# A change to a kernel

A Trainium2 kernel in raw Bass. Each change is traced through the code before it is run; then its result is given, and at the end why.

## The inputs

From the reference program:

~~~python
kernel_name = 'mk_xattn_ffn_d1_seqx_r8_88a702'
~~~

The reference program's inputs, by name, type and shape:

~~~text
x: float32 [1, 1024, 128]
ctx_1024: float32 [1, 6404, 128]
L0_xattn_Wq: float32 [128, 128]
L0_xattn_bq: float32 [128]
L0_xattn_Wk: float32 [128, 128]
L0_xattn_bk: float32 [128]
L0_xattn_Wv: float32 [128, 128]
L0_xattn_bv: float32 [128]
L0_xattn_Wo: float32 [128, 128]
L0_xattn_bo: float32 [128]
L0_ffn_ln1_w: float32 [128]
L0_ffn_ln1_b: float32 [128]
L0_ffn_ln2_w: float32 [128]
L0_ffn_ln2_b: float32 [128]
L0_ffn_Wqkv: float32 [128, 384]
L0_ffn_bqkv: float32 [384]
L0_ffn_Wo: float32 [128, 128]
L0_ffn_bo: float32 [128]
L0_ffn_gate_W: float32 [128, 8]
L0_ffn_fc1_w: float32 [8, 512, 128]
L0_ffn_fc1_b: float32 [8, 512]
L0_ffn_fc2_w: float32 [8, 128, 512]
L0_ffn_fc2_b: float32 [8, 128]
~~~

## The kernel

This version passes the check below. Parts that the changes do not touch are left out, as marked.

~~~python
from contextlib import ExitStack
import numpy as np
import concourse.bass as bass
from concourse import mybir
F32 = mybir.dt.float32
BF16 = mybir.dt.bfloat16
U32 = mybir.dt.uint32
ALU = mybir.AluOpType
ACT = mybir.ActivationFunctionType
AX = mybir.AxisListType
P = 128
D = 128
H, HD = 16, 8
N = 1024
NB = N // P
SK = 6404
KT = SK // P
TAIL = SK - KT * P
SKP = KT * P + 32
HG = 4
NG = H // HG
QH = 512
NHALF = N // QH
UNITS = NG * NHALF
QB = QH // P
PARTS = 3
PROD = PARTS * PARTS * HD
ROWS1 = 96
ROWS2 = ROWS1 + PARTS
VC = HD + 1
STEP = 3
TURNS = (KT - 2) // STEP
MCH = TURNS + 1
MK = SK // MCH
MW = SK - (MCH - 1) * MK
CW = 512
CHUNKS = -(-SK // CW)
VG = -(-KT // 4)
E, F, FC = 8, 512, 4
SCALE = float(np.float32(1.0) / np.sqrt(np.float32(HD)))
EPS = 1e-5
TILES = HG * QB
SLOTS = 4
AHEAD = 2
SPU = 1 + HG * KT
APU = 1 + KT
ORDER = ((0, "max", 1, "max", 2, "max", "values", "max", 3, "max"),
# ... lines 48 to 51 left out
def with_output(step):
    return 1 if 2 <= step < UNITS else 0
def first_use(step):
    n = AHEAD
    for s in range(step):
        n += TILES * MCH + with_output(s) + 1 - (AHEAD if s == UNITS - 1 else 0)
    return n
def loop_use(step):
    return first_use(step) + with_output(step) + TILES - AHEAD
def tile_use(u, t):
    if t < AHEAD:
        return t if u == 0 else maxima_use(u - 1) - AHEAD + t
    return first_use(u) + t - AHEAD if t < 2 * AHEAD else loop_use(u) - TILES + t
def maxima_use(step):
    return first_use(step + 1) - 1
def output_use(u):
    return first_use(u + 2) + AHEAD if u + 2 < UNITS else first_use(UNITS) + u + 2 - UNITS
def kts2(half):
    return (half + 1) * QB
def cols2(half, kt):
    return max(0, kt - half * QB) * P
def order2():
    HANDOVER = 200
# ... lines 75 to 107 left out
        half = u % NHALF
# ... lines 109 to 146 left out
def build(nc, A):
    ctx = ExitStack()
    with ctx:
        def sb(name, shape, dt=F32):
            return ctx.enter_context(nc.sbuf_tensor(name, shape, dt))
        def sem(name):
            return ctx.enter_context(nc.semaphore(name))
        ps = ctx.enter_context(nc.psum_tensor("ps", [P, 8, 512], F32))
        ACC = 7
        score_bank = lambda n: 4 + n % 3
        kparts = nc.dram_tensor("kparts", [PARTS, P, SKP], BF16, kind="Internal").ap()
        qparts = nc.dram_tensor("qparts", [PARTS, P, N], BF16, kind="Internal").ap()
        k2parts = nc.dram_tensor("k2parts", [PARTS, P, N], BF16, kind="Internal").ap()
        q2parts = nc.dram_tensor("q2parts", [PARTS, P, N], BF16, kind="Internal").ap()
        KS = sb("KS", [P, 2, HG * SKP], BF16)
        keys = [KS[:, p, :].rearrange("r (h n) -> r h n", h=HG) for p in range(2)]
        ctxT = KS[:, 1, 0:2 * SK].bitcast(F32)
# ... lines 164 to 170 left out
        QU = sb("QU", [P, 3, HG, QH], BF16)
        V = sb("V", [P, KT, H, VC])
        V2 = V[:, :, :, :].rearrange("k t h c -> k (t h c)")[:, 0:NB * H * VC].rearrange(
            "k (t h c) -> k t h c", t=NB, h=H)
        VTAIL = sb("VTAIL", [P, NG, P])
        VST = sb("VST", [P, STEP, HG, 32])
        PR = sb("PR", [P, STEP, HG, QH])
        PRf = PR[:, :, :, :].rearrange("k a h q -> k (a h q)")
        PTAIL = sb("PTAIL", [P, QH])
        OA = sb("OA", [P, QH])
        OX = sb("OX", [P, NB, D])
        X = sb("X", [P, NB, D])
        Z = sb("Z", [P, NB, D])
        NX = sb("NX", [P, NB, D])
        XT = sb("XT", [P, N])
        PM = sb("PM", [P, HG, QB, MCH])
        C32 = sb("C32", [P, HG, QB])
        C3 = sb("C3", [P, HG, QB, PARTS], BF16)
        RD = sb("RD", [P, QB, HG])
# ... lines 190 to 201 left out
        wq, wk, wv, wo, wo2 = (sb(n, [P, D]) for n in ("wq", "wk", "wv", "wo", "wo2"))
        wqkv = sb("wqkv", [P, 3 * D])
        gw = sb("gw", [P, E])
        cols = sb("cols", [P, 4])
# ... lines 206 to 215 left out
        QUf = QU[:, :, :, :].rearrange("r a h n -> r (a h n)")
        gT = QUf[0:E, 0:2 * N].bitcast(F32)
        gT3 = QUf[0:PARTS * E, 2 * N:3 * N]
        kf = PRf[:, 0:2 * CW].rearrange("p (a n) -> p a n", a=2)
        kr = PRf[:, 2 * CW:4 * CW].rearrange("p (a n) -> p a n", a=2)
        qf = PRf[:, 4 * CW:4 * CW + N]
        qr = PRf[:, 4 * CW + N:4 * CW + 2 * N]
        s0 = 4 * CW + 2 * N
        q3 = PRf[:, s0:s0 + PARTS * N // 2].bitcast(BF16).rearrange("p (j n) -> p j n", j=PARTS)
        K3 = KS[:, 1, 2 * SK:2 * SK + 2 * PARTS * CW].rearrange("p (a j n) -> p a j n", a=2, j=PARTS)
        k2f, k2r = PRf[:, 0:N], PRf[:, N:2 * N]
        v0 = NB * H * VC
        k23 = V[:, :, :, :].rearrange("k t h c -> k (t h c)")[:, v0:v0 + PARTS * N // 2].bitcast(BF16).rearrange(
            "p (j n) -> p j n", j=PARTS)
        ctx_in = [sem(f"ctx_in{c}") for c in range(CHUNKS)]
        names = """x_in wkv_in wq_in par_in const_in late_in pad_in
            kstored0 kstored1 qstored keys_in0 keys_in1 qu_in0 qu_in1 qu_in2 zrows_in
            k_proj k_f32 k_p1 k_r1 k_p2 k_p3 v_proj v_out ones_set
            ln_var ln_sqrt xn_ready xt_psum xt_ready q_proj q_f32 q_p1 q_r1 q_p2 q_p3
            p1_ready p1_free max_parts shift_rows shift_rows2 shift2_rows s_ready exp_done av_done acc_copied
            vst_ready ox_ready chain
# ... lines 237 to 240 left out
            dg_ready gt_psum gt_ready h_psum h_gelu g_psum h_gated h_used yt_copied
            yo_psum out_ready out_done""".split()
        S = {n: sem(n) for n in names}
        kstored = [S["kstored0"], S["kstored1"]]
        keys_in = [S["keys_in0"], S["keys_in1"]]
        qu_in = [S["qu_in0"], S["qu_in1"], S["qu_in2"]]
        cwidth = lambda c: min(CW, SK - c * CW)
        PLAN = [("k", 0), ("k", 1), ("k", 2), ("q", 0)]
        PLAN += [x for n in range(VG) for x in ([("k", n + 3)] if n + 3 < CHUNKS else []) + [("v", n)]]
        PLAN += [("vt", 0)]
        BASE1 = output_use(UNITS - 1) + 1 + SLOTS - 2
        READY2 = 1 - (SLOTS - 2)
        SBASE2 = [SPU * UNITS]
# ... lines 254 to 259 left out
        def _(sp):
            def put(dst, src, s):
                sp.dma_start(dst, src).then_inc(s, 16)
            put(wk[:, :], A["Wk"], S["wkv_in"])
            put(cols[:, :], A["cols"], S["wkv_in"])
            put(X[:, :, :], A["x"].rearrange("a (b p) d -> p (a b) d", p=P), S["x_in"])
            for c in range(CHUNKS):
                a, w = c * CW, cwidth(c)
                put(ctxT[:, a:a + w], A["ctxT"][:, a:a + w], ctx_in[c])
                if c == 0:
                    put(ident[:, :], A["ident"], S["const_in"])
                    put(wq[:, :], A["Wq"], S["wq_in"])
                    put(wv[:, :], A["Wv"], S["wq_in"])
# ... lines 273 to 275 left out
                S["keys_in0"])
            put(QU[PROD:ROWS1, :, :, :].rearrange("r a h n -> r (a h n)"), A["zrows"], S["zrows_in"])
            put(identb[:, :], A["identb"], S["const_in"])
            for kind, c in PLAN:
                if kind == "k":
                    sp.wait_ge(S["k_p3"], c + 1)
                    a, w = c * CW, cwidth(c)
                    put(kparts[:, :, a:a + w].rearrange("j p n -> p j n"), K3[:, c % 2, :, 0:w], kstored[c % 2])
                if kind == "q":
                    sp.wait_ge(S["q_p3"], 1)
                    put(qparts.rearrange("j p n -> p j n"), q3, S["qstored"])
            def stage_queries(u):
                g, half = divmod(u, NHALF)
                src = qparts[:, :, half * QH:(half + 1) * QH].rearrange("j (h d) n -> j d h n", d=HD)
                for j in range(PARTS):
                    for i in range(PARTS):
                        r = (PARTS * j + i) * HD
                        put(QU[r:r + HD, u % 3, :, :], src[i, :, g * HG:(g + 1) * HG, :], qu_in[u % 3])
            def stage_keys(g):
                src = kparts.rearrange("j (h d) n -> j d h n", d=HD)
                for j in range(PARTS):
                    for i in range(PARTS):
                        r = (PARTS * j + i) * HD
                        put(keys[g % 2][r:r + HD, :, :], src[j, :, g * HG:(g + 1) * HG, :], keys_in[g % 2])
            sp.wait_ge(S["qstored"], 16)
            stage_queries(0)
            sp.wait_ge(kstored[0], 16 * ((CHUNKS + 1) // 2))
            sp.wait_ge(kstored[1], 16 * (CHUNKS // 2))
            sp.wait_ge(S["pad_in"], 16)
            stage_keys(0)
            stage_queries(1)
            stage_queries(2)
            for n in ("bo", "l1w", "l1b", "l2w", "l2b", "bv2", "bo2"):
# ... lines 309 to 312 left out
            put(sel[:, :, :], A["sel"], S["late_in"])
            sp.wait_ge(S["av_done"], 1)
            put(keys[1][PROD:ROWS2, :, :], A["padrows"][:, None, :].to_broadcast([ROWS2 - PROD, HG, SKP]),
                S["keys_in1"])
            stage_keys(1)
            for u in range(UNITS):
                sp.wait_ge(S["av_done"], 1 + APU * (u + 1))
                if u + 3 < UNITS:
                    stage_queries(u + 3)
# ... lines 322 to 326 left out
            put(k2s[PROD:ROWS2, :, :], A["padrows"][:, None, 0:N].to_broadcast([ROWS2 - PROD, H, N]), S["k2_in"])
            sp.wait_ge(S["q2_p3"], 1)
            put(q2parts.rearrange("j p n -> p j n"), q3, S["q2stored"])
            sp.wait_ge(S["k2_p3"], 1)
            put(k2parts.rearrange("j p n -> p j n"), k23, S["k2stored"])
            sp.wait_ge(S["q2stored"], 16)
            srcq = q2parts.rearrange("j (h d) n -> j d h n", d=HD)
            srck = k2parts.rearrange("j (h d) n -> j d h n", d=HD)
            for j in range(PARTS):
                for i in range(PARTS):
                    r = (PARTS * j + i) * HD
                    put(q2s[r:r + HD, :, :], srcq[i], S["q2_in"])
            sp.wait_ge(S["k2stored"], 16)
            for j in range(PARTS):
                for i in range(PARTS):
                    r = (PARTS * j + i) * HD
                    put(k2s[r:r + HD, :, :], srck[j], S["k2_in"])
            for half in range(NHALF):
                sp.wait_ge(S["out_ready"], half + 1)
                put(A["out"].rearrange("a (b p) d -> p (a b) d", p=P)[:, half * QB:(half + 1) * QB, :],
                    NX[:, half * QB:(half + 1) * QB, :], S["out_done"])
            sp.wait_ge(S["out_done"], 16 * NHALF)
        @block.gpsimd
        def _(pool):
            pool.memset(V[:, :, :, HD:VC], 1.0).then_inc(S["ones_set"], 1)
            pool.memset(VTAIL[:, :, :], 0.0).then_inc(S["ones_set"], 1)
            pool.memset(VST[:, :, :, :], 0.0).then_inc(S["ones_set"], 1)
            pool.wait_ge(S["ones_set"], 3)
            for h in range(HG):
                pool.memset(VTAIL[32 * h:32 * h + TAIL, :, 32 * h + HD:32 * h + VC], 1.0).then_inc(S["ones_set"], 1)
            pool.wait_ge(S["ones_set"], 3 + HG)
            pool.wait_ge(S["v_out"], VG)
            def stage(u, kt, slot):
                if u or not (isinstance(kt, int) and kt < STEP):
                    pool.wait_ge(S["av_done"], APU * u + kt - 1)
                g = u // NHALF
                pool.tensor_copy(VST[:, slot, :, 0:VC], V[:, bass.ds(kt, 1), g * HG:(g + 1) * HG, :]
                                 .rearrange("k a h c -> k (a h) c")).then_inc(S["vst_ready"], 1)
            for u in range(UNITS):
                stage(u, 0, 0)
                stage(u, 1, 1)
                with pool.Fori(0, TURNS) as i:
                    for j in range(STEP):
                        stage(u, i * STEP + (j + 2), (j + 2) % STEP)
            pool.wait_ge(S["v2_out"], 1)
            pool.memset(V2[:, :, :, HD:VC], 1.0).then_inc(S["ones_set"], 1)
        @block.scalar
        def _(act):
            def ln_sqrt(n):
                act.wait_ge(S["ln_var"], n)
                act.activation(sd[:, :], ve[:, :], ACT.Sqrt).then_inc(S["ln_sqrt"], 1)
            act.wait_ge(S["wkv_in"], 32)
            ln_sqrt(1)
            for kind, c in PLAN:
                if kind == "k":
                    w = cwidth(c)
                    act.wait_ge(S["k_proj"], c + 1)
                    if c >= 2:
                        act.wait_ge(S["k_r1"], c - 1)
                    act.activation(kf[:, c % 2, 0:w], ps[:, score_bank(c), 0:w], ACT.Identity,
                                   bias=cols[:, 1:2]).then_inc(S["k_f32"], 1)
                    act.wait_ge(S["k_f32"], c + 1)
                    if c >= 2:
                        act.wait_ge(kstored[c % 2], 16 * (c // 2))
                    act.activation(K3[:, c % 2, 0, 0:w], kf[:, c % 2, 0:w], ACT.Copy).then_inc(S["k_p1"], 1)
                    act.wait_ge(S["k_r1"], c + 1)
                    act.activation(K3[:, c % 2, 1, 0:w], kr[:, c % 2, 0:w], ACT.Copy).then_inc(S["k_p2"], 1)
                if kind == "q":
                    for half in range(NHALF):
                        q = slice(half * QH, (half + 1) * QH)
                        act.wait_ge(S["q_f32"], half + 1)
                        act.activation(q3[:, 0, q], qf[:, q], ACT.Copy).then_inc(S["q_p1"], 1)
                    for half in range(NHALF):
                        q = slice(half * QH, (half + 1) * QH)
                        act.wait_ge(S["q_r1"], half + 1)
                        act.activation(q3[:, 1, q], qr[:, q], ACT.Copy).then_inc(S["q_p2"], 1)
            def exp_tile(n, dst, src):
                act.wait_ge(S["s_ready"], n + 1)
                act.activation(dst, src, ACT.Exp).then_inc(S["exp_done"], 1)
            def exp_keys(u, kt, slot):
                if u or not (isinstance(kt, int) and kt < STEP):
                    act.wait_ge(S["av_done"], APU * u + kt - 1)
                for h in range(HG):
                    first = isinstance(kt, int) and kt == 0
                    n = h if first else 1 + HG * kt + h
                    bank = score_bank(h if first else 1 + HG * slot + h)
                    exp_tile(SPU * u + n, PR[:, slot, h, :], ps[:, bank, :])
            def shift_rows(u, dst, bank):
                for h in (0, 1):
                    act.activation(dst[:, h, :], ps[32 * h:32 * h + PARTS, bank, :], ACT.Copy)\
                       .then_inc(S["shift_rows"], 1)
            for step in range(UNITS + 1):
# ... lines 419 to 432 left out
                if u >= 0:
                    act.wait_ge(S["av_done"], 1 + APU * (u + 1))
                    if u:
                        act.wait_ge(S["p1_free"], output_use(u - 1) + 1 + SLOTS)
                    act.activation(OA[:, :], ps[:, ACC, :], ACT.Copy).then_inc(S["acc_copied"], 1)
            act.wait_ge(S["ot_psum"], 2)
            act.activation(XT[:, QH:N], ps[:, 1, :], ACT.Copy).then_inc(S["ot_ready"], 1)
            ln_sqrt(2)
            ln_sqrt(3)
            act.wait_ge(S["nxt_psum"], 2)
            act.activation(XT[:, QH:N], ps[:, 5, :], ACT.Copy).then_inc(S["nxt_ready"], 1)
            for t, f, r in (("q2", qf, qr), ("k2", k2f, k2r)):
                parts = q3 if t == "q2" else k23
                act.wait_ge(S[t + "_f32"], 1)
                act.activation(parts[:, 0, :], f, ACT.Copy).then_inc(S[t + "_p1"], 1)
                act.wait_ge(S[t + "_r1"], 1)
                act.activation(parts[:, 1, :], r, ACT.Copy).then_inc(S[t + "_p2"], 1)
            for what, u, x in ITEMS2:
                g, half = divmod(u, NHALF)
                if what == "score":
                    kt, h = x
                    a = ABASE2[u] + kt
                    if h == 0:
                        act.wait_ge(S["av_done"], a - STEP + 2)
                    if u == 0 and kt == 0 and h == 0:
                        act.wait_ge(S["k2_p3"], 1)
# ... lines 459 to 474 left out
            act.wait_ge(S["o2t_psum"], 2)
            act.activation(XT[:, QH:N], ps[:, 1, :], ACT.Copy).then_inc(S["o2t_ready"], 1)
            ln_sqrt(4)
            act.wait_ge(S["n2t_psum"], 2)
            act.activation(XT[:, QH:N], ps[:, 5, :], ACT.Copy).then_inc(S["n2t_ready"], 1)
            act.wait_ge(S["gate_d"], 1)
            act.activation(gts[:, 1, :], gts[:, 0, :], ACT.Exp).then_inc(S["gate_e"], 1)
            for m in range(NHALF * E * FC):
# ... lines 483 to 486 left out
                act.activation(PRf[:, (m % 4) * QH:(m % 4 + 1) * QH], ps[:, m % 4, :], ACT.Gelu,
                               bias=b1c[:, e * FC + c:e * FC + c + 1]).then_inc(S["h_gelu"], 1)
            for half in range(NHALF):
                act.wait_ge(S["h_used"], (half + 1) * E * FC)
# ... lines 491 to 493 left out
        def _(dve):
            chained = [0]
            maxima_out = [0]
            def link(ins):
                chained[0] += 1
                ins.then_inc(S["chain"], 1)
                dve.wait_ge(S["chain"], chained[0])
            lns = [0]
            def layernorm(src, dst, last):
                for b in range(NB):
                    i = dve.bn_stats(st[:, b, :], src[:, b, :])
                link(i)
                for b in range(NB):
                    i = dve.bn_aggr(mv[:, b, :], st[:, b, :])
                link(i)
                lns[0] += 1
                dve.tensor_scalar(ve[:, :], mv[:, :, 1], EPS, None, ALU.add).then_inc(S["ln_var"], 1)
                dve.wait_ge(S["ln_sqrt"], lns[0])
                link(dve.reciprocal(rs[:, :], sd[:, :]))
                link(dve.tensor_tensor(nt[:, :], rs[:, :], rs[:, :], ALU.mult))
                link(dve.tensor_tensor(nt[:, :], nt[:, :], ve[:, :], ALU.mult))
                link(dve.tensor_scalar(nt[:, :], nt[:, :], -0.5, 1.5, ALU.mult, ALU.add))
                link(dve.tensor_tensor(rs[:, :], rs[:, :], nt[:, :], ALU.mult))
                for b in range(NB):
                    i = dve.tensor_scalar(dst[:, b, :], src[:, b, :], mv[:, b, 0:1], rs[:, b:b + 1],
                                          ALU.subtract, ALU.mult)
                last(i)
            def over_rows(dst, in0, row, op):
                return dve.tensor_tensor(dst, in0, row[:, None, :].to_broadcast([P, NB, D]), op)
            dve.wait_ge(S["x_in"], 16)
            layernorm(X, NX, lambda i: i.then_inc(S["xn_ready"], 1))
            vb = rows["bv"][:, :].rearrange("p (h d) -> p h d", d=HD)
            for kind, c in PLAN:
                if kind == "k":
                    w = cwidth(c)
                    dve.wait_ge(S["k_p1"], c + 1)
                    if c >= 2:
                        dve.wait_ge(S["k_p3"], c - 1)
                    dve.tensor_tensor(kr[:, c % 2, 0:w], kf[:, c % 2, 0:w], K3[:, c % 2, 0, 0:w],
                                      ALU.subtract).then_inc(S["k_r1"], 1)
                    dve.wait_ge(S["k_p2"], c + 1)
                    dve.tensor_tensor(K3[:, c % 2, 2, 0:w], kr[:, c % 2, 0:w], K3[:, c % 2, 1, 0:w],
                                      ALU.subtract).then_inc(S["k_p3"], 1)
                if kind == "q":
                    for half in range(NHALF):
                        dve.wait_ge(S["xt_psum"], half + 1)
                        dve.tensor_copy(XT[:, half * QH:(half + 1) * QH], ps[:, half, :]).then_inc(S["xt_ready"], 1)
                    dve.wait_ge(S["wkv_in"], 32)
                    for half in range(NHALF):
                        q = slice(half * QH, (half + 1) * QH)
                        dve.wait_ge(S["q_proj"], half + 1)
                        dve.tensor_scalar(qf[:, q], ps[:, 2 + half, :], cols[:, 0:1], SCALE,
                                          ALU.add, ALU.mult).then_inc(S["q_f32"], 1)
                    for half in range(NHALF):
                        q = slice(half * QH, (half + 1) * QH)
                        dve.wait_ge(S["q_p1"], half + 1)
                        dve.tensor_tensor(qr[:, q], qf[:, q], q3[:, 0, q], ALU.subtract).then_inc(S["q_r1"], 1)
                    for half in range(NHALF):
                        q = slice(half * QH, (half + 1) * QH)
                        dve.wait_ge(S["q_p2"], half + 1)
                        i = dve.tensor_tensor(q3[:, 2, q], qr[:, q], q3[:, 1, q], ALU.subtract)
                    i.then_inc(S["q_p3"], 1)
                if kind == "v":
                    n = min(4, KT - 4 * c)
                    dve.wait_ge(S["v_proj"], c + 1)
                    dve.wait_ge(S["wq_in"], 48)
                    dve.tensor_tensor(V[:, 4 * c:4 * c + n, :, 0:HD],
                                      ps[:, c % 2, 0:n * D].rearrange("p (t h d) -> p t h d", t=n, d=HD),
                                      vb[:, None, :, :].to_broadcast([P, n, H, HD]), ALU.add)\
                       .then_inc(S["v_out"], 1)
                if kind == "vt":
                    dve.wait_ge(S["av_done"], 1)
                    dve.wait_ge(S["ones_set"], 3 + HG)
                    for h in range(HG):
                        r = slice(32 * h, 32 * h + TAIL)
# ... lines 569 to 573 left out
            def negated_maxima_parts(partial):
                if partial is not None:
                    link(dve.tensor_reduce(C32[:, :, :], partial, AX.X, ALU.max, negate=True))
                for part in range(PARTS - 1):
                    link(dve.tensor_copy(C3[:, :, :, part], C32[:, :, :]))
                    link(dve.tensor_tensor(C32[:, :, :], C32[:, :, :], C3[:, :, :, part], ALU.subtract))
                dve.tensor_copy(C3[:, :, :, PARTS - 1], C32[:, :, :]).then_inc(S["max_parts"], 1)
                maxima_out[0] += 1
                dve.wait_ge(S["max_parts"], maxima_out[0])
            def negated_maxima_rows(dst, bank, n):
                dve.wait_ge(S["p1_ready"], n)
                dve.tensor_copy(dst[:, 2, :], ps[64:64 + PARTS, bank, :]).then_inc(S["shift_rows2"], 1)
                dve.tensor_copy(dst[:, 3, :], ps[96:96 + PARTS, bank, :]).then_inc(S["p1_free"], 1)
            def normalise(g, half, bank, n):
                dve.wait_ge(S["p1_ready"], n)
                t = ps[:, bank, :].rearrange("p (b h c) -> p b h c", b=QB, c=32)
                link(dve.reciprocal(RD[:, :, :], t[:, :, :, HD]))
                o = OX[:, half * QB:(half + 1) * QB, g * HG * HD:(g + 1) * HG * HD]
                dve.tensor_tensor(o.rearrange("p b (h d) -> p b h d", d=HD), t[:, :, :, 0:HD],
                                  RD[:, :, :, None].to_broadcast([P, QB, HG, HD]), ALU.mult)\
                   .then_inc(S["p1_free"], 1)
            def reduce_tile(n, t, bank, at):
                h, qb = divmod(t, QB)
                dve.wait_ge(S["p1_ready"], n + 1)
                dve.tensor_reduce(PM[:, h, qb, at], ps[:, bank, 0:MW], AX.X, ALU.max).then_inc(S["p1_free"], 1)
            def reduce_first(u, tiles):
                for t in tiles:
                    n = tile_use(u, t)
                    reduce_tile(n, t, n % SLOTS, slice(0, 1))
            reduce_first(0, range(AHEAD))
            for step in range(UNITS):
# ... lines 605 to 610 left out
                with dve.Fori(0, TURNS) as i:
                    for t in range(TILES):
                        reduce_tile(n0 + TILES * i + t, t, (n0 + t) % SLOTS, bass.ds(i + 1, 1))
                dve.wait_ge(S["p1_free"], n0 + TILES * TURNS + SLOTS)
                negated_maxima_parts(PM[:, :, :, :])
                if step < UNITS - 1:
# ... lines 617 to 688 left out
            link(over_rows(NX[:, :, :], NX[:, :, :], rows["l2w"], ALU.mult))
            over_rows(NX[:, :, :], NX[:, :, :], rows["l2b"], ALU.add).then_inc(S["n2_ready"], 1)
            dve.wait_ge(S["n2t_psum"], 1)
            dve.tensor_copy(XT[:, 0:QH], ps[:, 4, :]).then_inc(S["n2t_ready"], 1)
            link(dve.tensor_tensor(X[:, :, :], X[:, :, :], Z[:, :, :], ALU.add))
            dve.wait_ge(S["gl_ready"], 1)
# ... lines 695 to 700 left out
            link(i)
            dve.tensor_tensor(gts[:, 0, :], top[:, :, 1], top[:, :, 0], ALU.subtract).then_inc(S["gate_d"], 1)
            link(dve.tensor_copy(topf[:, :, :], topi[:, :, 0:2]))
            dve.wait_ge(S["gate_e"], 1)
# ... lines 705 to 732 left out
            for half in range(NHALF):
                dve.wait_ge(S["yo_psum"], half + 1)
                xs = X[:, half * QB:(half + 1) * QB, :].rearrange("p b d -> p (b d)")
                os = NX[:, half * QB:(half + 1) * QB, :].rearrange("p b d -> p (b d)")
                dve.tensor_tensor(os, xs, ps[:, half, :], ALU.add).then_inc(S["out_ready"], 1)
        @block.tensor
        def _(pe):
            def transposes(src, banks, ready):
                for half, bank in enumerate(banks):
                    for b in range(QB):
                        i = pe.transpose(ps[:, bank, b * P:(b + 1) * P], src[:, half * QB + b, :], ident[:, :])
                    i.then_inc(ready, 1)
            pe.wait_ge(S["wkv_in"], 32)
            seen = 0
            for kind, c in PLAN:
                if kind == "k":
                    pe.wait_ge(ctx_in[c], 16)
                    if c >= 3:
                        pe.wait_ge(S["k_f32"], c - 2)
                    w = cwidth(c)
                    pe.matmul(ps[:, score_bank(c), 0:w], wk[:, :], ctxT[:, c * CW:c * CW + w],
                              start=True, stop=True).then_inc(S["k_proj"], 1)
                if kind == "q":
                    pe.wait_ge(S["xn_ready"], 1)
                    pe.wait_ge(S["const_in"], 32)
                    pe.wait_ge(S["wq_in"], 48)
                    transposes(NX, (0, 1), S["xt_psum"])
                    for half in range(NHALF):
                        pe.wait_ge(S["xt_ready"], half + 1)
                        pe.matmul(ps[:, 2 + half, :], wq[:, :], XT[:, half * QH:(half + 1) * QH],
                                  start=True, stop=True).then_inc(S["q_proj"], 1)
                if kind == "v":
                    if c >= 2:
                        pe.wait_ge(S["v_out"], c - 1)
                    for t in range(4 * c, min(4 * c + 4, KT)):
                        i = pe.matmul(ps[:, c % 2, (t % 4) * D:(t % 4 + 1) * D], ctxT[:, t * P:(t + 1) * P],
                                      wv[:, :], start=True, stop=True)
                    i.then_inc(S["v_proj"], 1)
                if kind == "vt":
                    pe.wait_ge(S["q_f32"], NHALF)
# ... lines 773 to 776 left out
            def fill(n):
                pe.wait_ge(S["p1_free"], n + 1)
            def max_tile(u, n, t, bank, k0):
                h, qb = divmod(t, QB)
                fill(n)
                pe.matmul(ps[:, bank, 0:MW], QU[0:ROWS1, u % 3, h, qb * P:(qb + 1) * P],
                          keys[(u // NHALF) % 2][0:ROWS1, h, bass.ds(k0, MW)],
                          start=True, stop=True).then_inc(S["p1_ready"], 1)
            def score_tile(u, kt, h, bank):
                n = SPU * u + (h if isinstance(kt, int) and kt == 0 else 1 + HG * kt + h)
                if not isinstance(n, int) or n >= 3:
                    pe.wait_ge(S["exp_done"], n - 2)
                pe.matmul(ps[:, bank, :], keys[(u // NHALF) % 2][0:ROWS2, h, bass.ds(kt * P, P)],
                          QU[0:ROWS2, u % 3, h, :], start=True, stop=True).then_inc(S["s_ready"], 1)
            def values(u, kt, slot):
                first = isinstance(kt, int) and kt == 0
                pe.wait_ge(S["exp_done"], SPU * u + (HG if first else 1 + HG * (kt + 1)))
                pe.wait_ge(S["vst_ready"], KT * u + kt + 1)
                if first and u:
                    pe.wait_ge(S["acc_copied"], u)
                for h in range(HG):
                    i = pe.matmul(ps[32 * h:32 * h + 32, ACC, :], VST[:, slot, h, :],
                                  PR[:, slot, h, :], start=first, stop=False, skip_group_check=True,
                                  tile_position=(0, 32 * h))
                i.then_inc(S["av_done"], 1)
                return i
            def maxima_rows(n, bank):
                fill(n)
                for h in range(HG):
                    for b in range(QB):
                        i = pe.matmul(ps[32 * h:32 * h + PARTS, bank, b * P:(b + 1) * P],
                                      C3[:, h, b, :], identb[:, :], start=True, stop=True,
                                      tile_position=(0, 32 * h))
                i.then_inc(S["p1_ready"], 1)
            def output_blocks(n, bank, copies):
                pe.wait_ge(S["acc_copied"], copies)
                fill(n)
                for b in range(QB):
                    i = pe.transpose(ps[:, bank, b * P:(b + 1) * P], OA[:, b * P:(b + 1) * P], ident[:, :])
                i.then_inc(S["p1_ready"], 1)
            pe.wait_ge(S["zrows_in"], 16)
            pe.wait_ge(S["v_out"], VG)
            def first_tiles(u, *tiles):
                for t in tiles if u < UNITS else ():
                    n = tile_use(u, t)
                    max_tile(u, n, t, n % SLOTS, 0)
            def staged(u):
                g = u // NHALF
                pe.wait_ge(qu_in[u % 3], 16 * 9 * (u // 3 + 1))
                pe.wait_ge(keys_in[g % 2], 16 * (1 + 9 * (g // 2 + 1)))
            staged(0)
            first_tiles(0, *range(AHEAD))
            for step in range(UNITS + 1):
                u1, u2 = (step if step < UNITS else None), (step - 1 if step else None)
                def score(kt, *heads):
                    for h in heads:
                        score_tile(u2, kt, h, score_bank(1 + HG * kt + h))
# ... lines 834 to 836 left out
                else:
                    if u2:
                        pe.wait_ge(S["exp_done"], SPU * u2 - 2)
                    for h in range(HG):
                        if h < 2:
                            pe.wait_ge(S["shift_rows"], 2 * u2 + h + 1)
                        elif h == 2:
                            pe.wait_ge(S["shift_rows2"], u2 + 1)
                        else:
                            pe.wait_ge(S["p1_free"], maxima_use(u2) + 1 + SLOTS)
                        score_tile(u2, 0, h, score_bank(h))
                    if step >= 2:
                        n = output_use(step - 2)
                        output_blocks(n, n % SLOTS, step - 1)
                    pe.wait_ge(S["exp_done"], SPU * u2 + 2)
                    for h in range(HG):
                        i = pe.matmul(ps[32 * h:32 * h + 32, score_bank(HG), :],
# ... lines 854 to 863 left out
                    score(1, 3)
                    first_tiles(step, 12, 13, 14, 15)
                n0 = loop_use(step)
                with pe.Fori(0, TURNS) as i:
                    t = 0
                    for j in range(STEP):
                        for what in ORDER[j]:
                            if what == "max" and u1 is not None:
                                max_tile(u1, n0 + TILES * i + t, t, (n0 + t) % SLOTS, i * MK + MK)
                                t += 1
                            if what == "values" and u2 is not None:
                                values(u2, i * STEP + (j + 1), (j + 1) % STEP)
                            if isinstance(what, int) and u2 is not None:
                                score_tile(u2, i * STEP + (j + 2), what, score_bank(1 + HG * (j + 2) + what))
                if u2 is not None:
                    values(u2, KT - 1, (KT - 1) % STEP)
                if u1 is not None:
                    if u1 < UNITS - 1:
                        staged(u1 + 1)
                        first_tiles(u1 + 1, *range(AHEAD))
                    pe.wait_ge(S["max_parts"], u1 + 1)
                    maxima_rows(maxima_use(u1), maxima_use(u1) % SLOTS)
                if u2 is not None:
                    pe.matmul(ps[:, ACC, :], VTAIL[:, u2 // NHALF, :], PTAIL[:, :], start=False, stop=True,
                              skip_group_check=True).then_inc(S["av_done"], 1)
            n = output_use(UNITS - 1)
            output_blocks(n, n % SLOTS, UNITS)
# ... lines 891 to 914 left out
            pe.wait_ge(S["k2_in"], 16 * 10)
            pe.wait_ge(S["ones_set"], 4 + HG)
            for what, u, x in ITEMS2:
                g, half = divmod(u, NHALF)
# ... lines 919 to 923 left out
                if what == "max":
# ... lines 925 to 932 left out
                    pe.matmul(ps[:, bank + q0 // 512, q0 % 512:q0 % 512 + P], identb[:, :], maskq[:, :],
                              start=False, stop=True, skip_group_check=True).then_inc(S["p1_ready"], 1)
                if what == "rows":
                    pe.wait_ge(S["max_parts"], UNITS + u + 1)
# ... lines 937 to 979 left out
            def up(m):
                half, e, c = m // (E * FC), (m // FC) % E, m % FC
                if m >= 4:
                    pe.wait_ge(S["h_gelu"], m - 3)
                pe.matmul(ps[:, m % 4, :], fc1[:, e, c * P:(c + 1) * P], XT[:, half * QH:(half + 1) * QH],
                          start=True, stop=True).then_inc(S["h_psum"], 1)
            def gate(k):
                half, e = divmod(k, E)
                if k >= 2:
                    pe.wait_ge(S["h_gated"], FC * (k - 1))
                pe.matmul(ps[:, 4 + k % 2, :], sel[:, e, :], gT3[:, half * QH:(half + 1) * QH],
                          start=True, stop=True).then_inc(S["g_psum"], 1)
# ... lines 992 to 1003 left out
            MM = NHALF * E * FC
# ... lines 1005 to 1025 left out
def kernel(**inputs):
# ... lines 1027 to 1042 left out
    arrays = {
# ... lines 1044 to 1054 left out
        "iota": np.tile(np.arange(E, dtype=np.float32), (P, 1)), "sel": sel,
# ... lines 1056 to 1059 left out
    dram = {n: nc.dram_tensor("in_" + n, v.shape, mybir.dt.from_np(v.dtype), kind="ExternalInput").ap()
            for n, v in arrays.items()}
    dram["out"] = nc.dram_tensor("out", (1, N, D), F32, kind="ExternalOutput").ap()
# ... lines 1063 to 1066 left out
~~~

## The check

Each version is built for the chip and then run in the instruction-level simulator with its race detector on. The run must end, and the outputs must be finite and agree with the reference within bounds. A version can fail by a data race, a semaphore race, a deadlock, NaN or inf, wrong values, a read of memory that it has not written, or a refusal by the build. The simulator fills memory that was never written with NaN and refuses most reads of bytes that still belong to an earlier tile. The race detector takes semaphore waits and drains, with what follows from them, as order. Queue order serves between TensorE's matmuls and transposes, except in the row-tile case below; on another engine it does not order a compute instruction's write after an earlier compute instruction's read, whatever the distance. It also counts as data races, when nothing orders them, two engines on one PSUM bank and 32-partition quadrant, reads included; two matmuls from different row tiles of one tiling mode into one bank and quadrant; and two Pool instructions in which different Q7 cores both read or both write the same 16 partitions, the cores being counted from each operand's start partition. A wait on an engine's compute instruction covers its earlier compute instructions. Most reads of SBUF or PSUM bytes last written under another tensor's name are refused, padding included.

## Change 1, to the kernel above

~~~diff
--- before.py
+++ after.py
@@ -35,6 +35,9 @@
 MW = SK - (MCH - 1) * MK
 CW = 512
 CHUNKS = -(-SK // CW)
+KRING = 4
+KSEG = 7 * CW
+TSEG = (KSEG - MW) // MK
 VG = -(-KT // 4)
 E, F, FC = 8, 512, 4
 SCALE = float(np.float32(1.0) / np.sqrt(np.float32(HD)))
@@ -216,21 +219,20 @@
         QUf = QU[:, :, :, :].rearrange("r a h n -> r (a h n)")
         gT = QUf[0:E, 0:2 * N].bitcast(F32)
         gT3 = QUf[0:PARTS * E, 2 * N:3 * N]
-        kf = PRf[:, 0:2 * CW].rearrange("p (a n) -> p a n", a=2)
-        kr = PRf[:, 2 * CW:4 * CW].rearrange("p (a n) -> p a n", a=2)
+        kr = PRf[:, 0:4 * CW].rearrange("p (a n) -> p a n", a=KRING)
         qf = PRf[:, 4 * CW:4 * CW + N]
         qr = PRf[:, 4 * CW + N:4 * CW + 2 * N]
         s0 = 4 * CW + 2 * N
         q3 = PRf[:, s0:s0 + PARTS * N // 2].bitcast(BF16).rearrange("p (j n) -> p j n", j=PARTS)
-        K3 = KS[:, 1, 2 * SK:2 * SK + 2 * PARTS * CW].rearrange("p (a j n) -> p a j n", a=2, j=PARTS)
+        K3 = KS[:, 1, 2 * SK:2 * SK + KRING * PARTS * CW].rearrange("p (a j n) -> p a j n", a=KRING, j=PARTS)
         k2f, k2r = PRf[:, 0:N], PRf[:, N:2 * N]
         v0 = NB * H * VC
         k23 = V[:, :, :, :].rearrange("k t h c -> k (t h c)")[:, v0:v0 + PARTS * N // 2].bitcast(BF16).rearrange(
             "p (j n) -> p j n", j=PARTS)
         ctx_in = [sem(f"ctx_in{c}") for c in range(CHUNKS)]
         names = """x_in wkv_in wq_in par_in const_in late_in pad_in
-            kstored0 kstored1 qstored keys_in0 keys_in1 qu_in0 qu_in1 qu_in2 zrows_in
-            k_proj k_f32 k_p1 k_r1 k_p2 k_p3 v_proj v_out ones_set
+            kstored0 kstored1 kstored2 kstored3 keys_rest qstored keys_in0 keys_in1 qu_in0 qu_in1 qu_in2 zrows_in
+            k_proj k_p1 k_r1 k_p2 k_p3 v_proj v_out ones_set
             ln_var ln_sqrt xn_ready xt_psum xt_ready q_proj q_f32 q_p1 q_r1 q_p2 q_p3
             p1_ready p1_free max_parts shift_rows shift_rows2 shift2_rows s_ready exp_done av_done acc_copied
             vst_ready ox_ready chain
@@ -241,13 +243,12 @@
             dg_ready gt_psum gt_ready h_psum h_gelu g_psum h_gated h_used yt_copied
             yo_psum out_ready out_done""".split()
         S = {n: sem(n) for n in names}
-        kstored = [S["kstored0"], S["kstored1"]]
+        kstored = [S[f"kstored{a}"] for a in range(KRING)]
         keys_in = [S["keys_in0"], S["keys_in1"]]
         qu_in = [S["qu_in0"], S["qu_in1"], S["qu_in2"]]
         cwidth = lambda c: min(CW, SK - c * CW)
-        PLAN = [("k", 0), ("k", 1), ("k", 2), ("q", 0)]
-        PLAN += [x for n in range(VG) for x in ([("k", n + 3)] if n + 3 < CHUNKS else []) + [("v", n)]]
-        PLAN += [("vt", 0)]
+        PLAN = [("xt", 0), ("v", 0), ("qf", 0), ("v", 1), ("q1", 0), ("v", 2), ("q2", 0)]
+        PLAN += [("v", n) for n in range(3, VG)] + [("vt", 0)]
         BASE1 = output_use(UNITS - 1) + 1 + SLOTS - 2
         READY2 = 1 - (SLOTS - 2)
         SBASE2 = [SPU * UNITS]
@@ -260,13 +261,13 @@
         def _(sp):
             def put(dst, src, s):
                 sp.dma_start(dst, src).then_inc(s, 16)
+            put(X[:, :, :], A["x"].rearrange("a (b p) d -> p (a b) d", p=P), S["x_in"])
             put(wk[:, :], A["Wk"], S["wkv_in"])
             put(cols[:, :], A["cols"], S["wkv_in"])
-            put(X[:, :, :], A["x"].rearrange("a (b p) d -> p (a b) d", p=P), S["x_in"])
             for c in range(CHUNKS):
                 a, w = c * CW, cwidth(c)
                 put(ctxT[:, a:a + w], A["ctxT"][:, a:a + w], ctx_in[c])
-                if c == 0:
+                if c == 3:
                     put(ident[:, :], A["ident"], S["const_in"])
                     put(wq[:, :], A["Wq"], S["wq_in"])
                     put(wv[:, :], A["Wv"], S["wq_in"])
@@ -276,14 +277,6 @@
                 S["keys_in0"])
             put(QU[PROD:ROWS1, :, :, :].rearrange("r a h n -> r (a h n)"), A["zrows"], S["zrows_in"])
             put(identb[:, :], A["identb"], S["const_in"])
-            for kind, c in PLAN:
-                if kind == "k":
-                    sp.wait_ge(S["k_p3"], c + 1)
-                    a, w = c * CW, cwidth(c)
-                    put(kparts[:, :, a:a + w].rearrange("j p n -> p j n"), K3[:, c % 2, :, 0:w], kstored[c % 2])
-                if kind == "q":
-                    sp.wait_ge(S["q_p3"], 1)
-                    put(qparts.rearrange("j p n -> p j n"), q3, S["qstored"])
             def stage_queries(u):
                 g, half = divmod(u, NHALF)
                 src = qparts[:, :, half * QH:(half + 1) * QH].rearrange("j (h d) n -> j d h n", d=HD)
@@ -291,18 +284,29 @@
                     for i in range(PARTS):
                         r = (PARTS * j + i) * HD
                         put(QU[r:r + HD, u % 3, :, :], src[i, :, g * HG:(g + 1) * HG, :], qu_in[u % 3])
-            def stage_keys(g):
+            def stage_keys(g, a=0, b=SKP, s=None):
                 src = kparts.rearrange("j (h d) n -> j d h n", d=HD)
                 for j in range(PARTS):
                     for i in range(PARTS):
                         r = (PARTS * j + i) * HD
-                        put(keys[g % 2][r:r + HD, :, :], src[j, :, g * HG:(g + 1) * HG, :], keys_in[g % 2])
+                        put(keys[g % 2][r:r + HD, :, a:b], src[j, :, g * HG:(g + 1) * HG, a:b],
+                            s or keys_in[g % 2])
+            for c in range(CHUNKS):
+                sp.wait_ge(S["k_p3"], c + 1)
+                a, w = c * CW, cwidth(c)
+                put(kparts[:, :, a:a + w].rearrange("j p n -> p j n"), K3[:, c % KRING, :, 0:w], kstored[c % KRING])
+                if (c + 1) * CW == KSEG + CW:
+                    for r in range(KRING):
+                        sp.wait_ge(kstored[r], 16 * len(range(r, c, KRING)))
+                    stage_keys(0, 0, KSEG)
+            sp.wait_ge(S["q_p3"], 1)
+            put(qparts.rearrange("j p n -> p j n"), q3, S["qstored"])
+            for r in range(KRING):
+                sp.wait_ge(kstored[r], 16 * len(range(r, CHUNKS, KRING)))
             sp.wait_ge(S["qstored"], 16)
             stage_queries(0)
-            sp.wait_ge(kstored[0], 16 * ((CHUNKS + 1) // 2))
-            sp.wait_ge(kstored[1], 16 * (CHUNKS // 2))
             sp.wait_ge(S["pad_in"], 16)
-            stage_keys(0)
+            stage_keys(0, KSEG, SKP, S["keys_rest"])
             stage_queries(1)
             stage_queries(2)
             for n in ("bo", "l1w", "l1b", "l2w", "l2b", "bv2", "bo2"):
@@ -377,27 +381,25 @@
                 act.activation(sd[:, :], ve[:, :], ACT.Sqrt).then_inc(S["ln_sqrt"], 1)
             act.wait_ge(S["wkv_in"], 32)
             ln_sqrt(1)
-            for kind, c in PLAN:
-                if kind == "k":
+            for c in range(CHUNKS + 1):
+                if c < CHUNKS:
                     w = cwidth(c)
                     act.wait_ge(S["k_proj"], c + 1)
-                    if c >= 2:
-                        act.wait_ge(S["k_r1"], c - 1)
-                    act.activation(kf[:, c % 2, 0:w], ps[:, score_bank(c), 0:w], ACT.Identity,
-                                   bias=cols[:, 1:2]).then_inc(S["k_f32"], 1)
-                    act.wait_ge(S["k_f32"], c + 1)
-                    if c >= 2:
-                        act.wait_ge(kstored[c % 2], 16 * (c // 2))
-                    act.activation(K3[:, c % 2, 0, 0:w], kf[:, c % 2, 0:w], ACT.Copy).then_inc(S["k_p1"], 1)
-                    act.wait_ge(S["k_r1"], c + 1)
-                    act.activation(K3[:, c % 2, 1, 0:w], kr[:, c % 2, 0:w], ACT.Copy).then_inc(S["k_p2"], 1)
-                if kind == "q":
-                    for half in range(NHALF):
-                        q = slice(half * QH, (half + 1) * QH)
+                    if c >= KRING:
+                        act.wait_ge(kstored[c % KRING], 16 * (c // KRING))
+                    act.activation(K3[:, c % KRING, 0, 0:w], ps[:, score_bank(c), 0:w], ACT.Identity,
+                                   bias=cols[:, 1:2]).then_inc(S["k_p1"], 1)
+                if c >= 1:
+                    b, w = (c - 1) % KRING, cwidth(c - 1)
+                    act.wait_ge(S["k_r1"], c)
+                    act.activation(K3[:, b, 1, 0:w], kr[:, b, 0:w], ACT.Copy).then_inc(S["k_p2"], 1)
+            for kind, c in PLAN:
+                for half in range(NHALF):
+                    q = slice(half * QH, (half + 1) * QH)
+                    if kind == "q1":
                         act.wait_ge(S["q_f32"], half + 1)
                         act.activation(q3[:, 0, q], qf[:, q], ACT.Copy).then_inc(S["q_p1"], 1)
-                    for half in range(NHALF):
-                        q = slice(half * QH, (half + 1) * QH)
+                    if kind == "q2":
                         act.wait_ge(S["q_r1"], half + 1)
                         act.activation(q3[:, 1, q], qr[:, q], ACT.Copy).then_inc(S["q_p2"], 1)
             def exp_tile(n, dst, src):
@@ -523,42 +525,43 @@
             dve.wait_ge(S["x_in"], 16)
             layernorm(X, NX, lambda i: i.then_inc(S["xn_ready"], 1))
             vb = rows["bv"][:, :].rearrange("p (h d) -> p h d", d=HD)
+            dve.wait_ge(S["wkv_in"], 32)
+            for c in range(CHUNKS + 1):
+                if c < CHUNKS:
+                    b, w = c % KRING, cwidth(c)
+                    dve.wait_ge(S["k_p1"], c + 1)
+                    if c >= KRING:
+                        dve.wait_ge(S["k_p3"], c - KRING + 1)
+                    dve.scalar_tensor_tensor(out=kr[:, b, 0:w], in0=ps[:, score_bank(c), 0:w], scalar=cols[:, 1:2],
+                                             in1=K3[:, b, 0, 0:w], op0=ALU.add, op1=ALU.subtract)\
+                       .then_inc(S["k_r1"], 1)
+                if c >= 1:
+                    b, w = (c - 1) % KRING, cwidth(c - 1)
+                    dve.wait_ge(S["k_p2"], c)
+                    dve.tensor_tensor(K3[:, b, 2, 0:w], kr[:, b, 0:w], K3[:, b, 1, 0:w],
+                                      ALU.subtract).then_inc(S["k_p3"], 1)
             for kind, c in PLAN:
-                if kind == "k":
-                    w = cwidth(c)
-                    dve.wait_ge(S["k_p1"], c + 1)
-                    if c >= 2:
-                        dve.wait_ge(S["k_p3"], c - 1)
-                    dve.tensor_tensor(kr[:, c % 2, 0:w], kf[:, c % 2, 0:w], K3[:, c % 2, 0, 0:w],
-                                      ALU.subtract).then_inc(S["k_r1"], 1)
-                    dve.wait_ge(S["k_p2"], c + 1)
-                    dve.tensor_tensor(K3[:, c % 2, 2, 0:w], kr[:, c % 2, 0:w], K3[:, c % 2, 1, 0:w],
-                                      ALU.subtract).then_inc(S["k_p3"], 1)
-                if kind == "q":
-                    for half in range(NHALF):
+                for half in range(NHALF):
+                    q = slice(half * QH, (half + 1) * QH)
+                    if kind == "xt":
                         dve.wait_ge(S["xt_psum"], half + 1)
-                        dve.tensor_copy(XT[:, half * QH:(half + 1) * QH], ps[:, half, :]).then_inc(S["xt_ready"], 1)
-                    dve.wait_ge(S["wkv_in"], 32)
-                    for half in range(NHALF):
-                        q = slice(half * QH, (half + 1) * QH)
+                        dve.tensor_copy(XT[:, q], ps[:, half, :]).then_inc(S["xt_ready"], 1)
+                    if kind == "qf":
                         dve.wait_ge(S["q_proj"], half + 1)
                         dve.tensor_scalar(qf[:, q], ps[:, 2 + half, :], cols[:, 0:1], SCALE,
                                           ALU.add, ALU.mult).then_inc(S["q_f32"], 1)
-                    for half in range(NHALF):
-                        q = slice(half * QH, (half + 1) * QH)
+                    if kind == "q1":
                         dve.wait_ge(S["q_p1"], half + 1)
                         dve.tensor_tensor(qr[:, q], qf[:, q], q3[:, 0, q], ALU.subtract).then_inc(S["q_r1"], 1)
-                    for half in range(NHALF):
-                        q = slice(half * QH, (half + 1) * QH)
-                        dve.wait_ge(S["q_p2"], half + 1)
-                        i = dve.tensor_tensor(q3[:, 2, q], qr[:, q], q3[:, 1, q], ALU.subtract)
-                    i.then_inc(S["q_p3"], 1)
+                if kind == "q2":
+                    dve.wait_ge(S["q_p2"], NHALF)
+                    dve.tensor_tensor(q3[:, 2, :], qr, q3[:, 1, :], ALU.subtract).then_inc(S["q_p3"], 1)
                 if kind == "v":
                     n = min(4, KT - 4 * c)
                     dve.wait_ge(S["v_proj"], c + 1)
                     dve.wait_ge(S["wq_in"], 48)
                     dve.tensor_tensor(V[:, 4 * c:4 * c + n, :, 0:HD],
-                                      ps[:, c % 2, 0:n * D].rearrange("p (t h d) -> p t h d", t=n, d=HD),
+                                      ps[:, score_bank(CHUNKS + c), 0:n * D].rearrange("p (t h d) -> p t h d", t=n, d=HD),
                                       vb[:, None, :, :].to_broadcast([P, n, H, HD]), ALU.add)\
                        .then_inc(S["v_out"], 1)
                 if kind == "vt":
@@ -743,30 +746,32 @@
                         i = pe.transpose(ps[:, bank, b * P:(b + 1) * P], src[:, half * QB + b, :], ident[:, :])
                     i.then_inc(ready, 1)
             pe.wait_ge(S["wkv_in"], 32)
-            seen = 0
+            for c in range(CHUNKS):
+                w = cwidth(c)
+                pe.wait_ge(ctx_in[c], 16)
+                if c >= 3:
+                    pe.wait_ge(S["k_r1"], c - 2)
+                pe.matmul(ps[:, score_bank(c), 0:w], wk[:, :], ctxT[:, c * CW:c * CW + w],
+                          start=True, stop=True).then_inc(S["k_proj"], 1)
             for kind, c in PLAN:
-                if kind == "k":
-                    pe.wait_ge(ctx_in[c], 16)
-                    if c >= 3:
-                        pe.wait_ge(S["k_f32"], c - 2)
-                    w = cwidth(c)
-                    pe.matmul(ps[:, score_bank(c), 0:w], wk[:, :], ctxT[:, c * CW:c * CW + w],
-                              start=True, stop=True).then_inc(S["k_proj"], 1)
-                if kind == "q":
+                if kind == "xt":
                     pe.wait_ge(S["xn_ready"], 1)
                     pe.wait_ge(S["const_in"], 32)
                     pe.wait_ge(S["wq_in"], 48)
                     transposes(NX, (0, 1), S["xt_psum"])
+                if kind == "qf":
                     for half in range(NHALF):
                         pe.wait_ge(S["xt_ready"], half + 1)
                         pe.matmul(ps[:, 2 + half, :], wq[:, :], XT[:, half * QH:(half + 1) * QH],
                                   start=True, stop=True).then_inc(S["q_proj"], 1)
                 if kind == "v":
-                    if c >= 2:
-                        pe.wait_ge(S["v_out"], c - 1)
+                    if c < 3:
+                        pe.wait_ge(S["k_r1"], CHUNKS + c - 2)
+                    else:
+                        pe.wait_ge(S["v_out"], c - 2)
                     for t in range(4 * c, min(4 * c + 4, KT)):
-                        i = pe.matmul(ps[:, c % 2, (t % 4) * D:(t % 4 + 1) * D], ctxT[:, t * P:(t + 1) * P],
-                                      wv[:, :], start=True, stop=True)
+                        i = pe.matmul(ps[:, score_bank(CHUNKS + c), (t % 4) * D:(t % 4 + 1) * D],
+                                      ctxT[:, t * P:(t + 1) * P], wv[:, :], start=True, stop=True)
                     i.then_inc(S["v_proj"], 1)
                 if kind == "vt":
                     pe.wait_ge(S["q_f32"], NHALF)
@@ -864,17 +869,20 @@
                     score(1, 3)
                     first_tiles(step, 12, 13, 14, 15)
                 n0 = loop_use(step)
-                with pe.Fori(0, TURNS) as i:
-                    t = 0
-                    for j in range(STEP):
-                        for what in ORDER[j]:
-                            if what == "max" and u1 is not None:
-                                max_tile(u1, n0 + TILES * i + t, t, (n0 + t) % SLOTS, i * MK + MK)
-                                t += 1
-                            if what == "values" and u2 is not None:
-                                values(u2, i * STEP + (j + 1), (j + 1) % STEP)
-                            if isinstance(what, int) and u2 is not None:
-                                score_tile(u2, i * STEP + (j + 2), what, score_bank(1 + HG * (j + 2) + what))
+                for begin, end in ((0, TSEG), (TSEG, TURNS)) if step == 0 else ((0, TURNS),):
+                    if begin:
+                        pe.wait_ge(S["keys_rest"], 16 * 9)
+                    with pe.Fori(begin, end) as i:
+                        t = 0
+                        for j in range(STEP):
+                            for what in ORDER[j]:
+                                if what == "max" and u1 is not None:
+                                    max_tile(u1, n0 + TILES * i + t, t, (n0 + t) % SLOTS, i * MK + MK)
+                                    t += 1
+                                if what == "values" and u2 is not None:
+                                    values(u2, i * STEP + (j + 1), (j + 1) % STEP)
+                                if isinstance(what, int) and u2 is not None:
+                                    score_tile(u2, i * STEP + (j + 2), what, score_bank(1 + HG * (j + 2) + what))
                 if u2 is not None:
                     values(u2, KT - 1, (KT - 1) % STEP)
                 if u1 is not None:
~~~

### Trace

1. Hunks, in order.
- Constants: `KRING = 4`, `KSEG = 7 * CW`, `TSEG`.
- Views: `kf` goes; `kr` gets four slots in `PRf[0:4*CW]`; `K3` gets four slots in `KS[:, 1]`.
- Names: `k_f32` goes; `kstored2`, `kstored3` and `keys_rest` come. `PLAN` loses its "k" entries and splits "q".
- SP: `X` is loaded first, ident/wq/wv after chunk 3, a store loop over a ring of four, keys staged in two column ranges.
- ACT and DVE: the key loop is skewed by one chunk; the DVE residual reads PSUM through `scalar_tensor_tensor`.
- PE: all key matmuls first; V groups move to banks 4 to 6; step 0's maxima loop is split at `TSEG`.

2. Numbers. SK = 6404, KT = 50, SKP = 6432, CHUNKS = 13 (last width 260), TURNS = 16, MCH = 17, MK = 376, MW = 388. KSEG = 3584, TSEG = 3196 // 376 = 8. `K3` spans 12808 to 12808 + 6144 = 18952, inside the 25728 elements of one `KS` half and above `ctxT`, which ends at 12808. `kr` fills 0 to 2048 of `PRf`, and `qf` still starts at 2048. No memory grows. Semaphores grow by two net.

3. Is the new DVE operand set legal? `in0` is PSUM fp32, `in1` is SBUF bf16, `scalar=cols[:, 1:2]` is an SBUF fp32 column, and the output is fp32 SBUF. The PSUM page of the Trainium skill allows one PSUM tensor input, and there is one. All start at partition 0. `cols` is covered by the added `dve.wait_ge(S["wkv_in"], 32)` (two puts). The value is (ps + bias) − bf16(ps + bias), the same residual as before.

4. Key pipeline banks. Chunk c uses bank 4 + c % 3. ACT reads it after `k_proj` c+1 and raises `k_p1`. DVE reads it only after `k_p1` c+1, so the two readers are never in one bank together; ACT's next read is another bank. PE for c = 3 waits `k_r1` ≥ 1, so DVE's read of chunk 0, and ACT's behind it, are done. For c = 12 it waits 10, meaning chunk 9 in bank 4 is done. This replaces the removed `k_f32` wait.

5. Key pipeline SBUF.
- `K3` slot at c = 4: ACT waits `kstored[0]` ≥ 16, chunk 0's store. At c = 12: `kstored[0]` ≥ 48, chunks 0, 4, 8. Part 1 of chunk c−1 is written later still; DVE's part 2 follows `k_p2`, hence that wait.
- `kr` at c = 4: DVE waits `k_p3` ≥ 1, so chunk 0's last read is complete; ACT's read of `kr` came before through `k_p2`.
- DVE's read of its own `kr` follows `k_p2` ≥ c, which ACT raised after `k_r1` ≥ c. The store waits `k_p3` c+1, which covers all three parts.

6. Can the skew deadlock? ACT in trip c needs `k_r1` ≥ c, from DVE trip c−1. DVE in trip c needs `k_p1` c+1 from ACT's first half of trip c, and `k_p2` ≥ c from its second half, which only needs DVE trip c−1. ACT's `kstored` wait needs `k_p3` c−3 from DVE trip c−3. SP issues every context load before its stores. The layernorm's sqrt precedes the key loop on ACT. The chain runs out to trip 13.

7. SP at c = 7: (7+1)·512 = 4096 = KSEG + CW, so the branch fires once. Waits over range(r, 7, 4): 32, 32, 32, 16. Chunk 7's own store has already been issued on `kstored[3]`. Can its partial increments meet the wait for 16 while chunk 3's store is unfinished? The DMA page of the Trainium skill warns of exactly two transfers in flight on one semaphore. But ACT at c = 7 waits `kstored[3]` ≥ 16 before producing chunk 7, and SP's put follows `k_p3` ≥ 8, which depends on it. Chunk 3 has therefore landed before chunk 7's store starts, and the two increments are ordered. Chunks 4 to 6 are the latest on their semaphores and are waited in full.

8. Staged ranges. The first range reads `kparts` columns 0 to 3584, chunks 0 to 6, all waited. Stores of 7 and up touch other columns. The second range follows the waits 64, 48, 48, 48 (4, 3, 3, 3 chunks) and `pad_in`. `keys_in0` receives the pad put plus nine = 160, which `staged(0)` asks for; the rest goes to `keys_rest`, so group 2's 304 still adds up.

9. PE reads of the halves. First tiles read columns 0 to 388. The first loop's last turn, i = 7, starts at 3008 and ends at 3396, below 3584. Turn 8 reads 3384 to 3772, after `keys_rest` ≥ 144, which is nine puts. Turn 15 ends at 6404. Indices continue with i from 8, so `fill` values match DVE's unsplit loop. Step 0 has no scores; later steps follow the wait on the same engine.

10. V banks. v0: bank 4 + 13 % 3 = 5, previous user chunk 10, wait `k_r1` ≥ 11. v1: bank 6, chunk 11, wait 12. v2: bank 4, chunk 12, wait 13. v3: bank 5, wait `v_out` ≥ 1. v12 waits 10, covering group 9 in its bank. DVE reads the same bank expression. First score tiles come after `v_out` ≥ VG.

11. Query order. PE: xt, v0, qf, v1, then only V groups. DVE: xt, v0, qf, v1, q1, v2, q2. ACT: q1, q2. `qf` needs `xt_ready`, raised before v0 on DVE; q1 needs `q_p1` from ACT, which needs `q_f32`; q2 waits `q_p2` = 2. No cycle arises. `qr` is read by DVE after ACT's `q_p2`, itself after `q_r1`. Banks 0 to 3 are freed by `xt_ready` and `q_f32` waits before the tiles.

12. Reuse. `keys[1]` is overwritten after `av_done` ≥ 1; the V and tail reads of `ctxT` precede that, and all `K3` stores were waited. `PR` is first written by exp after scores, behind `keys_rest`, hence behind `k_p3` = 13 and `qstored`.

13. Left-out lines: the vt body (bank, `p1_free` seeds) and the third `wq_in` put are not visible. The printed `q_f32` wait for vt stands; nothing printed still uses `kf`, `k_f32` or `seen`.

14. Weighing: no fault followed to an end. The riskiest access is the early staging of `kparts` behind `kstored[3]` ≥ 16 with chunk 7 in flight; ACT's `act.wait_ge(kstored[c % KRING], 16 * (c // KRING))` closes it. The forecast is a pass, with a small residue for a semaphore complaint there.

Verdict before the run: it passes the check (chance of passing: 84 in 100).

### Result

The version passed the check.

## Why change 1 passed

A near version failed with a semaphore race:

~~~text
SemaphoreRace: PE (I-5267) waits for semaphore $125 keys_in0 >= 160, which can be met by SP (I-73) (incremented it to 16), SP (I-96) (incremented it to 32), SP (I-97) (incremented it to 48), SP (I-98) (incremented it to 64), SP (I-99) (incremented it to 80), SP (I-100) (incremented it to 96), SP (I-101) (incremented it to 112), SP (I-102) (incremented it to 128), SP (I-103) (incremented it to 144), SP (I-104) (incremented it to 160) and also by SP (I-100) (incremented it to 96), SP (I-101) (incremented it to 112), SP (I-102) (incremented it to 128), SP (I-103) (incremented it to 144), SP (I-104) (incremented it to 160), SP (I-132) (incremented it to 176), SP (I-133) (incremented it to 192),  [cut]
~~~

From that version to this one:

~~~diff
--- before.py
+++ after.py
@@ -232,5 +232,5 @@
         ctx_in = [sem(f"ctx_in{c}") for c in range(CHUNKS)]
         names = """x_in wkv_in wq_in par_in const_in late_in pad_in
-            kstored0 kstored1 kstored2 kstored3 qstored keys_in0 keys_in1 qu_in0 qu_in1 qu_in2 zrows_in
+            kstored0 kstored1 kstored2 kstored3 keys_rest qstored keys_in0 keys_in1 qu_in0 qu_in1 qu_in2 zrows_in
             k_proj k_p1 k_r1 k_p2 k_p3 v_proj v_out ones_set
             ln_var ln_sqrt xn_ready xt_psum xt_ready q_proj q_f32 q_p1 q_r1 q_p2 q_p3
@@ -285,10 +285,11 @@
                         r = (PARTS * j + i) * HD
                         put(QU[r:r + HD, u % 3, :, :], src[i, :, g * HG:(g + 1) * HG, :], qu_in[u % 3])
-            def stage_keys(g, a=0, b=SKP):
+            def stage_keys(g, a=0, b=SKP, s=None):
                 src = kparts.rearrange("j (h d) n -> j d h n", d=HD)
                 for j in range(PARTS):
                     for i in range(PARTS):
                         r = (PARTS * j + i) * HD
-                        put(keys[g % 2][r:r + HD, :, a:b], src[j, :, g * HG:(g + 1) * HG, a:b], keys_in[g % 2])
+                        put(keys[g % 2][r:r + HD, :, a:b], src[j, :, g * HG:(g + 1) * HG, a:b],
+                            s or keys_in[g % 2])
             for c in range(CHUNKS):
                 sp.wait_ge(S["k_p3"], c + 1)
@@ -306,5 +307,5 @@
             stage_queries(0)
             sp.wait_ge(S["pad_in"], 16)
-            stage_keys(0, KSEG, SKP)
+            stage_keys(0, KSEG, SKP, S["keys_rest"])
             stage_queries(1)
             stage_queries(2)
@@ -825,9 +826,9 @@
                     n = tile_use(u, t)
                     max_tile(u, n, t, n % SLOTS, 0)
-            def staged(u, all_keys=True):
+            def staged(u):
                 g = u // NHALF
                 pe.wait_ge(qu_in[u % 3], 16 * 9 * (u // 3 + 1))
-                pe.wait_ge(keys_in[g % 2], 16 * (1 + 9 * (g // 2 + (1 if g % 2 or u < NHALF and not all_keys else 2))))
-            staged(0, all_keys=False)
+                pe.wait_ge(keys_in[g % 2], 16 * (1 + 9 * (g // 2 + 1)))
+            staged(0)
             first_tiles(0, *range(AHEAD))
             for step in range(UNITS + 1):
@@ -871,5 +872,5 @@
                 for begin, end in ((0, TSEG), (TSEG, TURNS)) if step == 0 else ((0, TURNS),):
                     if begin:
-                        staged(0)
+                        pe.wait_ge(S["keys_rest"], 16 * 9)
                     with pe.Fori(begin, end) as i:
                         t = 0
~~~

The easiest place to break was staging group 0's keys in two batches of nine DMAs. SP waits on `k_p3`, `q_p3`, `kstored`, `qstored` and `pad_in` between the batches, but not on `keys_in0`.

In the near version both batches incremented `keys_in0`, and PE's first wait asked for 16 * (1 + 9) = 160. The message lists I-73 and I-96 to I-104, ten increments reaching 160, and a second set running from I-100 through I-132 and I-133. I-73 is likely the pad-row put, and I-132 and I-133 likely belong to the second batch; the list is cut. To the detector, later completions could therefore fill the count in place of some of the first nine.

Here `stage_keys(0, KSEG, SKP, S["keys_rest"])` moves the second nine away. Up to `staged(0)`, only the pad put and the first nine raise `keys_in0`, so 160 needs all ten. `pe.wait_ge(S["keys_rest"], 16 * 9)` needs all nine of the rest before turn 8, whose columns 3384 to 3772 cross KSEG = 3584; turn 7 ends at 3396.

The rule comes from the message, and the Trainium skill's DMA page agrees: one semaphore per in-flight slot. The near version on a chip: not run.

The trace in hindsight. Step 8 decided it by giving the second batch its own count, with step 9's column ranges. It only counted 160, however, and did not ask whether the two batches could mix on `keys_in0`. Step 14 named the `kstored[3]` wait as riskiest; that closure is sound, since ACT's wait for 16 at c = 7 precedes chunk 7's store.

Step 11 is false in "then only V groups": PE also runs `("vt", 0)`, whose first printed line waits `q_f32`.

Step 12's claim that the tail reads of `ctxT` precede `av_done` ≥ 1 rests on left-out vt lines, as step 13 partly admits. The pass settles that doubt, and step 14's residue about `kstored[3]`, for the simulator only.

To carry over. When a DMA load is split into two batches so that a consumer can start after the first, check that each increment from the second batch on the semaphore that the early wait counts is ordered after that wait or after the increments it counts; a right total does not show which transfers landed.
